# A change to a kernel

A Trainium2 kernel in Tile for eight cores. Each change is traced through the code before it is run; then its result is given, and at the end why.

## The inputs

From the reference program:

~~~python
kernel_name = 'mk_flamingo_gated_d1_seqx_r4_d23034'
~~~

The reference program's inputs, by name, type and shape, before any split over the cores:

~~~text
x: bfloat16 [32, 128, 256]
ctx_1024: bfloat16 [32, 128, 256]
g_xattn: bfloat16 [1]
g_ffn: bfloat16 [1]
L0_xattn_Wi: bfloat16 [256, 256]
L0_xattn_bi: bfloat16 [256]
L0_xattn_Wg: bfloat16 [256, 256]
L0_xattn_bg: bfloat16 [256]
L0_xattn_A: bfloat16 [256, 256]
L0_xattn_Bm: bfloat16 [256, 256]
L0_xattn_Wo: bfloat16 [256, 256]
L0_xattn_bo: bfloat16 [256]
L0_xattn_decay: bfloat16 [1, 16, 1]
L0_ffn_w_shared_in: bfloat16 [256, 512]
L0_ffn_w_shared_out: bfloat16 [256, 256]
L0_ffn_w1_shared: bfloat16 [256, 512]
L0_ffn_w2: bfloat16 [8, 256, 256]
L0_ffn_w_gate: bfloat16 [256, 8]
L0_ffn_gate_bias: bfloat16 [8]
~~~

## The kernel

This version passes the check below.

~~~python
import contextlib
from concourse import mybir
import concourse.bass as bass
dt = mybir.dt
ACT = mybir.ActivationFunctionType
OP = mybir.AluOpType
AX = mybir.AxisListType
BF, F32, F16 = dt.bfloat16, dt.float32, dt.float16
NR = 4
TW = 32
N0, N1 = 8, 5
def input_shard_spec():
    b8 = (("core_a", "core_b", "hbm"), None, None)
    return {"x": b8, "ctx_1024": b8}
def kernel(tc, ins, outs):
    nc = tc.nc
    out = outs[0]
    with contextlib.ExitStack() as es:
        cp = es.enter_context(tc.tile_pool(name="cp", bufs=1))
        wp = es.enter_context(tc.tile_pool(name="wp", bufs=2))
        psz = es.enter_context(tc.tile_pool(name="psz", bufs=1, space=bass.MemoryType.PSUM))
        pst = es.enter_context(tc.tile_pool(name="pst", bufs=4, space=bass.MemoryType.PSUM))
        psa = es.enter_context(tc.tile_pool(name="psa", bufs=2, space=bass.MemoryType.PSUM))
        def psum(shape, dtype=F32, pool=None, tag="t"):
            pool = pool or pst
            return pool.tile(shape, dtype, tag=tag, name=tag)
        x_d, c_d = ins["x"], ins["ctx_1024"]
        xt = [cp.tile([128, 256], BF, name=f"xt{c}") for c in range(NR)]
        ct = [cp.tile([128, 256], BF, name=f"ct{c}") for c in range(NR)]
        wn = {k: cp.tile([128, 2, 256], BF, name="n" + k) for k in ("Wi", "Wg", "A", "Bm", "Wo")}
        wsi = cp.tile([128, 2, 512], BF, name="wsi")
        w1 = cp.tile([128, 2, 512], BF, name="w1")
        wso = cp.tile([128, 2, 256], BF, name="wso")
        w2 = cp.tile([128, 2, 8, 256], BF, name="w2")
        wgt = cp.tile([128, 2, 8], BF, name="wgt")
        wgh = cp.tile([128, 2, 8], BF, name="wgh")
        bias = cp.tile([1, 3, 256], BF, name="bias")
        bos = cp.tile([1, 256], F16, name="bos")
        gbias = cp.tile([1, 8], BF, name="gbias")
        gbh = cp.tile([1, 8], BF, name="gbh")
        dec = cp.tile([128, 2], BF, name="dec")
        g2 = cp.tile([128, 2], BF, name="g2")
        idf = cp.tile([128, 128], F32, name="idf")
        idb = cp.tile([128, 128], BF, name="idb")
        idh = cp.tile([128, 128], F16, name="idh")
        zw = cp.tile([128, 512], BF, name="zw")
        onesr = cp.tile([1, 384], BF, name="onesr")
        onesh = cp.tile([1, 128], F16, name="onesh")
        iot = cp.tile([128, 2, 8], dt.uint32, name="iot")
        act0 = cp.tile([128, 1], F32, name="act0")
        mhalf = cp.tile([128, 1], F32, name="mhalf")
        nc.vector.memset(act0[:], 0.0)
        nc.vector.memset(idf[:], 0.0)
        nc.vector.memset(zw[:], 0.0)
        nc.gpsimd.affine_select(out=idf[:], in_=idf[:], compare_op=OP.not_equal, fill=1.0, base=0,
                                pattern=[[-1, 128]], channel_multiplier=1)
        nc.vector.tensor_copy(idb[:], idf[:])
        nc.vector.tensor_copy(idh[:], idf[:])
        nc.vector.memset(onesr[:], 1.0)
        nc.vector.memset(onesh[:], 1.0)
        nc.vector.memset(mhalf[:], -0.5)
        junk = cp.tile([128, 1], F32, name="junk")
        nc.scalar.activation(junk[:], act0[:], ACT.Silu)
        def load_tok(eng, dst, src, c):
            eng.dma_start(out=dst[:], in_=src[:, TW * c:TW * (c + 1), :].rearrange("b t d -> t b d"))
        def load_w(eng, dst, key, n):
            eng.dma_start(out=dst[:], in_=ins[key][:, :].rearrange("(k p) n -> p k n", p=128))
        load_tok(nc.sync, ct[0], c_d, 0)
        load_tok(nc.scalar, xt[0], x_d, 0)
        dsrc = ins["L0_xattn_decay"]
        load_w(nc.scalar, wn["Wi"], "L0_xattn_Wi", 256)
        for k in range(2):
            nc.sync.dma_start(
                out=dec[:, k:k + 1],
                in_=dsrc[0, 8 * k:8 * k + 8, 0:1].unsqueeze(1).broadcast_to([8, 16, 1]))
        load_w(nc.scalar, wn["Wg"], "L0_xattn_Wg", 256)
        nc.sync.dma_start(out=bias[0:1, 0, :], in_=ins["L0_xattn_bi"][:].unsqueeze(0))
        nc.sync.dma_start(out=bias[0:1, 1, :], in_=ins["L0_xattn_bg"][:].unsqueeze(0))
        load_w(nc.sync, wn["A"], "L0_xattn_A", 256)
        load_w(nc.sync, wn["Bm"], "L0_xattn_Bm", 256)
        for c in range(1, NR):
            load_tok(nc.sync, ct[c], c_d, c)
            load_tok(nc.sync, xt[c], x_d, c)
        nc.gpsimd.dma_start(out=g2[:, 0:1], in_=ins["g_xattn"][:].unsqueeze(0).broadcast_to([128, 1]))
        nc.gpsimd.dma_start(out=g2[:, 1:2], in_=ins["g_ffn"][:].unsqueeze(0).broadcast_to([128, 1]))
        nc.gpsimd.dma_start(out=gbias[0:1, :], in_=ins["L0_ffn_gate_bias"][:].unsqueeze(0))
        load_w(nc.gpsimd, wgt, "L0_ffn_w_gate", 8)
        nc.gpsimd.dma_start(out=bias[0:1, 2, :], in_=ins["L0_xattn_bo"][:].unsqueeze(0))
        load_w(nc.sync, wn["Wo"], "L0_xattn_Wo", 256)
        load_w(nc.sync, wsi, "L0_ffn_w_shared_in", 512)
        load_w(nc.sync, w1, "L0_ffn_w1_shared", 512)
        load_w(nc.sync, wso, "L0_ffn_w_shared_out", 256)
        for k in range(2):
            nc.sync.dma_start(
                out=w2[:, k, :, :],
                in_=ins["L0_ffn_w2"][:, 128 * k:128 * k + 128, :].rearrange("e p c -> p e c"))
        decf = cp.tile([128, 2], F32, name="decf")
        nc.vector.tensor_copy(decf[:], dec[:])
        D0 = cp.tile([128, 2, 4, 3 * TW], F32, name="D0")
        for k in range(2):
            nc.gpsimd.tensor_copy(D0[:, k, :, :].rearrange("p b t -> p (b t)"),
                                  decf[:, k:k + 1].broadcast_to([128, 12 * TW]))
        nc.gpsimd.memset(D0[:, :, :, 0:1], 0.0)
        Da = cp.tile([128, 2, 4, TW], F32, name="Da")
        for k in range(2):
            nc.vector.tensor_copy(Da[:, k, :, :].rearrange("p b t -> p (b t)"),
                                  decf[:, k:k + 1].broadcast_to([128, 4 * TW]))
        nc.vector.memset(Da[:, :, :, 0:1], 0.0)
        TT = {}
        def make_wt(key, outs_):
            p = psum([128, 2, 256], BF)
            for ec in range(2):
                for dc in range(2):
                    nc.tensor.transpose(p[:, dc, 128 * ec:128 * ec + 128],
                                        wn[key][:, ec, 128 * dc:128 * dc + 128], idb[:])
            for name, dty, scale, eng in outs_:
                t = cp.tile([128, 2, 256], dty, name="T" + name)
                if eng is nc.scalar:
                    nc.scalar.activation(t[:], p[:], ACT.Copy, scale=scale)
                else:
                    nc.vector.tensor_scalar(t[:], p[:], scale, None, OP.mult)
                TT[name] = t
        G = cp.tile([128, 2, 512], F16, name="G")
        Phi = cp.tile([128, 2, 512], BF, name="Phi")
        Plo = cp.tile([128, 2, 512], BF, name="Plo")
        u = cp.tile([128, 2, 512], F16, name="u")
        nc.vector.memset(u[:, :, 0:4], 0.0)
        sw = cp.tile([128, 2, 512], F16, name="sw")
        sf = cp.tile([128, 2, 512], F16, name="sf")
        rprev = [None]
        def layernorm_stats(src, nm):
            st = wp.tile([128, 6], F32, name="bst")
            nc.vector.bn_stats(st[:], src)
            mv = wp.tile([128, 2], F32, name="bmv")
            nc.vector.bn_aggr(mv[:], st[:])
            rs = wp.tile([128, 1], F32, name="brs")
            nc.gpsimd.tensor_scalar(rs[:], mv[:, 1:2], 1e-5, None, OP.add)
            nc.gpsimd.tensor_tensor(rs[:], rs[:], mhalf[:], OP.pow)
            return mv, rs
        def head(c0, c1, mid=None):
            nr = c1 - c0
            n, T = 128 * nr, TW * nr
            first = c0 == 0
            w = slice(128 * c0, 128 * c1)
            sfx = "a" if first else "b"
            D = Da if first else D0
            loe = nc.vector if first else nc.gpsimd
            def t32(nm, dty=F32):
                return cp.tile([128, 2, n], dty, name=nm + sfx)
            pc = psum([128, 2, n], BF)
            for k in range(2):
                for c in range(nr):
                    nc.tensor.transpose(pc[:, k, 128 * c:128 * c + 128],
                                        ct[c0 + c][:, 128 * k:128 * k + 128], idb[:])
            kv = cp.tile([128, 2, 4, T], F32, name="kv" + sfx)
            r = cp.tile([128, 2, 4, T], F32, name="r" + sfx)
            for k in range(2):
                nc.scalar.activation(kv[:, k, :, :].rearrange("p b t -> p t b"),
                                     pc[:, k, :].rearrange("p (t b) -> p t b", b=4), ACT.Square)
            for k in range(2):
                if not first:
                    nc.vector.scalar_tensor_tensor(
                        kv[:, k, :, 0:1], rprev[0][:, k, :, TW - 1:TW], decf[:, k:k + 1],
                        kv[:, k, :, 0:1], OP.mult, OP.add)
                nc.vector.tensor_tensor_scan(r[:, k, :, :].rearrange("p b t -> p (b t)"),
                                             D[:, k, :, :].rearrange("p b t -> p (b t)"),
                                             kv[:, k, :, :].rearrange("p b t -> p (b t)"), 0.0, OP.mult, OP.add)
            rprev[0] = r
            qs = []
            for c in range(c0, c1):
                mv, rs = layernorm_stats(xt[c][:], "q")
                q = cp.tile([128, 256], F32, name=f"q{c}")
                if first:
                    nc.vector.tensor_scalar(q[:], xt[c][:], mv[:, 0:1], rs[:], OP.subtract, OP.mult)
                else:
                    nb = wp.tile([128, 1], F32, name="nb")
                    nc.gpsimd.tensor_scalar(nb[:], mv[:, 0:1], rs[:], -1.0, OP.mult, OP.mult)
                    nc.scalar.activation(q[:], xt[c][:], ACT.Identity, bias=nb[:], scale=rs[:])
                qs.append(q)
            ret, rh, rl = t32("ret"), t32("rh", BF), t32("rl", BF)
            for k in range(2):
                pq = psum([128, n])
                for c in range(nr):
                    nc.tensor.transpose(pq[:, 128 * c:128 * c + 128], qs[c][:, 128 * k:128 * k + 128], idf[:])
                nc.vector.tensor_tensor(ret[:, k, :].rearrange("p (t b) -> p t b", b=4),
                                        pq[:].rearrange("p (t b) -> p t b", b=4),
                                        r[:, k, :, :].rearrange("p b t -> p t b"), OP.mult)
                nc.scalar.copy(rh[:, k, :], ret[:, k, :])
                loe.tensor_tensor(rl[:, k, :], ret[:, k, :], rh[:, k, :], OP.subtract)
            def mmul(terms, b=None):
                ps = [psum([128, n]) for m in range(2)]
                st = [True, True]
                if b is not None:
                    for m in range(2):
                        nc.tensor.matmul(ps[m][:], bias[0:1, b, 128 * m:128 * m + 128], onesr[0:1, 0:n],
                                         start=True, stop=False)
                        st[m] = False
                for i, (X, W, k) in enumerate(terms):
                    for m in range(2):
                        nc.tensor.matmul(ps[m][:], TT[W][:, k, 128 * m:128 * m + 128], X[:, k, :],
                                         start=st[m], stop=(i == len(terms) - 1))
                        st[m] = False
                return ps
            pin = mmul([(rh, "Wi", 0), (rl, "Wi", 0), (rh, "Wi", 1), (rl, "Wi", 1)], 0)
            ih, il = t32("ih", BF), t32("il", BF)
            for m in range(2):
                nc.scalar.copy(ih[:, m, :], pin[m][:])
                nc.vector.tensor_tensor(il[:, m, :], pin[m][:], ih[:, m, :], OP.subtract)
            if mid:
                mid()
            pg = mmul([(ih, "Wg", 0), (ih, "Wg", 1), (il, "Wg", 0), (il, "Wg", 1)], 1)
            th, cc, ch, cl = t32("th"), t32("cc"), t32("ch", BF), t32("cl", BF)
            for m in range(2):
                nc.scalar.activation(th[:, m, :], pg[m][:], ACT.Tanh, scale=0.5)
                nc.vector.scalar_tensor_tensor(cc[:, m, :], th[:, m, :], 1.0, pin[m][:], OP.subtract, OP.mult,
                                               reverse0=True)
                nc.scalar.copy(ch[:, m, :], cc[:, m, :])
                loe.tensor_tensor(cl[:, m, :], cc[:, m, :], ch[:, m, :], OP.subtract)
                nc.vector.tensor_scalar(G[:, m, w], th[:, m, :], 1.0, None, OP.add)
            pp = mmul([(ih, "Bm", 0), (ih, "Bm", 1), (il, "Bm", 0), (il, "Bm", 1),
                       (ch, "A", 0), (ch, "A", 1), (cl, "A", 0), (cl, "A", 1)])
            for m in range(2):
                nc.scalar.activation(sw[:, m, w], pp[m][:], ACT.Tanh)
                nc.scalar.copy(Phi[:, m, w], pp[m][:])
                nc.vector.tensor_tensor(Plo[:, m, w], pp[m][:], Phi[:, m, w], OP.subtract)
        def emit_u(c, lo, m=None):
            ms = slice(0, 2) if m is None else slice(m, m + 1)
            hi = 128 * c + 128
            nc.vector.tensor_tensor(u[:, ms, lo + 4:hi], G[:, ms, lo + 4:hi], sw[:, ms, lo:hi - 4], OP.mult)
        badm = cp.tile([128, NR], F32, name="badm")
        zc = [0]
        def first_u(c):
            emit_u(c, 128 * c)
        def sweep(c, a, final):
            b0 = 128 * c
            if c > 0:
                nc.vector.tensor_tensor(u[:, :, b0:b0 + 4], G[:, :, b0:b0 + 4],
                                        (sf if done[c - 1] else sw)[:, :, b0 - 4:b0], OP.mult)
            lo, hi = b0 + 4 * a, b0 + 128
            n = hi - lo
            dst = sf if final else sw
            if c == 0:
                z = [psum([128, 128], F32, psz, f"z{m}") for m in range(2)]
                for m in range(2):
                    nc.tensor.matmul(z[m][:, 0:n], idb[:], Phi[:, m, lo:hi], start=True, stop=False)
                    nc.tensor.matmul(z[m][:, 0:n], idb[:], Plo[:, m, lo:hi], start=False, stop=False)
                for k in range(2):
                    for m in range(2):
                        nc.tensor.matmul(z[m][:, 0:n], TT["A"][:, k, 128 * m:128 * m + 128], u[:, k, lo:hi],
                                         start=False, stop=(k == 1))
                for m in range(2):
                    nc.scalar.activation(dst[:, m, lo:hi], z[m][:, 0:n], ACT.Tanh)
                    if not final:
                        emit_u(c, lo, m)
            else:
                zc[0] ^= 1
                z = psum([128, 2, 128], F32, psz, f"z{zc[0]}")
                nc.tensor.matmul(z[:, :, 0:n], idb[:], Phi[:, :, lo:hi], start=True, stop=False,
                                 skip_group_check=True)
                nc.tensor.matmul(z[:, :, 0:n], idb[:], Plo[:, :, lo:hi], start=False, stop=False,
                                 skip_group_check=True)
                for k in range(2):
                    for m in range(2):
                        nc.tensor.matmul(z[:, m, 0:n], TT["A"][:, k, 128 * m:128 * m + 128], u[:, k, lo:hi],
                                         start=False, stop=(k == 1), skip_group_check=True)
                nc.scalar.activation(dst[:, :, lo:hi], z[:, :, 0:n], ACT.Tanh)
                if not final:
                    emit_u(c, lo)
            if final:
                done[c] = True
        done = [False] * NR
        def check(c):
            w = slice(128 * c, 128 * c + 128)
            d = wp.tile([128, 2, 128], F16, name="d")
            nc.gpsimd.tensor_tensor(d[:], sf[:, :, w], sw[:, :, w], OP.subtract)
            nc.vector.tensor_reduce(badm[:, c:c + 1], d[:], AX.XY, OP.max, apply_absolute_value=True)
        def tail(c):
            w = slice(128 * c, 128 * c + 128)
            py = psum([128, 256], F32, psa, "acc")
            nc.tensor.matmul(py[:], idb[:], xt[c][:], start=True, stop=False, skip_group_check=True)
            nc.tensor.matmul(py[:], onesh[0:1, :], bos[0:1, :], start=False, stop=False, skip_group_check=True)
            for k in range(2):
                nc.tensor.matmul(py[:], sf[:, k, w], TT["Wo"][:, k, :], start=False, stop=(k == 1),
                                 skip_group_check=True)
            mv, rs = layernorm_stats(py[:], "h")
            h = wp.tile([128, 256], F16, name="h")
            nc.vector.tensor_scalar(h[:], py[:], mv[:, 0:1], rs[:], OP.subtract, OP.mult)
            ph = psum([128, 2, 128], F16)
            for k in range(2):
                nc.tensor.transpose(ph[:, k, :], h[:, 128 * k:128 * k + 128], idh[:])
            hT = wp.tile([128, 2, 128], F16, name="hT")
            nc.scalar.copy(hT[:], ph[:])
            pl = psum([128, 8], F32)
            nc.tensor.matmul(pl[:], onesr[0:1, 0:128], gbh[0:1, :], start=True, stop=False)
            for k in range(2):
                nc.tensor.matmul(pl[:], hT[:, k, :], wgh[:, k, :], start=False, stop=(k == 1))
            top = wp.tile([128, 8], F32, name="top")
            nc.vector.max(top[:], pl[:])
            tt = wp.tile([128, 8], F32, name="tt")
            nc.scalar.activation(tt[:], pl[:], ACT.Tanh, bias=top[:, 0:1], scale=-1.0)
            idx = wp.tile([128, 8], dt.uint32, name="idx")
            nc.vector.max_index(idx[:], top[:], pl[:])
            eq = wp.tile([128, 2, 8], F32, name="eq")
            nc.vector.tensor_tensor(eq[:], iot[:], idx[:, 0:2].unsqueeze(2).broadcast_to([128, 2, 8]), OP.is_equal)
            mk = wp.tile([128, 8], F32, name="mk")
            nc.vector.tensor_tensor(mk[:], eq[:, 0, :], eq[:, 1, :], OP.add)
            t1 = wp.tile([128, 8], F32, name="t1")
            nc.vector.tensor_scalar(t1[:], tt[:], 1.0, None, OP.add)
            ex = wp.tile([128, 8], F32, name="ex")
            sm = wp.tile([128, 1], F32, name="sm")
            nc.vector.reciprocal(t1[:], t1[:])
            nc.vector.scalar_tensor_tensor(ex[:], tt[:], 1.0, t1[:], OP.subtract, OP.mult,
                                           accum_out=sm[:])
            rsm = wp.tile([128, 1], F32, name="rsm")
            nc.vector.reciprocal(rsm[:], sm[:])
            we = wp.tile([128, 8], BF, name="we")
            nc.vector.scalar_tensor_tensor(we[:], ex[:], rsm[:], mk[:], OP.mult, OP.mult)
            wb = wp.tile([128, 8, 128], BF, name="wb")
            for hf in range(2):
                pb = psum([128, 4, 128])
                for e in range(4):
                    nc.tensor.matmul(pb[:, e, :], we[:, 4 * hf + e:4 * hf + e + 1].broadcast_to([128, 128]),
                                     idb[:], start=True, stop=True)
                nc.scalar.copy(wb[:, 4 * hf:4 * hf + 4, :], pb[:])
            hid = []
            for j, W in ((1, w1), (0, wsi)):
                pj = psum([128, 4, 128])
                for f in range(4):
                    for k in range(2):
                        nc.tensor.matmul(pj[:, f, :], W[:, k, 128 * f:128 * f + 128], hT[:, k, :],
                                         start=(k == 0), stop=(k == 1))
                sa = wp.tile([128, 2, 128], F32, name=f"sa{j}")
                nc.scalar.activation(sa[:], pj[:, 0:2, :], ACT.Silu)
                hd = wp.tile([128, 2, 128], BF, name=f"hd{j}")
                nc.vector.scalar_tensor_tensor(hd[:], sa[:], tg[:, 1:2], pj[:, 2:4, :], OP.mult, OP.mult)
                hid.append(hd)
            hw = wp.tile([128, 2, 8, 128], BF, name="hw")
            for k in range(2):
                nc.vector.tensor_tensor(hw[:, k, :, :], wb[:],
                                        hid[0][:, k, :].unsqueeze(1).broadcast_to([128, 8, 128]), OP.mult)
            for k in range(2):
                nc.tensor.matmul(py[:], hid[1][:, k, :], wso[:, k, :], start=False, stop=False,
                                 skip_group_check=True)
            for k in range(2):
                for e in range(8):
                    nc.tensor.matmul(py[:], hw[:, k, e, :], w2[:, k, e, :], start=False,
                                     stop=(e == 7 and k == 1), skip_group_check=True)
            o = cp.tile([128, 256], BF, name=f"o{c}")
            nc.scalar.copy(o[:], py[:])
            every = cp.tile([128, 8, 256], BF, name=f"ev{c}")
            with tc.collective(replica_groups=[list(range(8))], shared_outs=[every[:]], sems=1) as cc:
                cc.remote_dma_broadcast_einops(every[:], o[:], remote_sem=cc.sems[0], repeat="R p f -> S p R f")
                cc.wait_inc(cc.sems[0], 16, acquire=[every[:]])
            for b in range(4):
                eng = nc.scalar if (c == NR - 1 and b % 2) else nc.sync
                eng.dma_start(
                    out=out[:, TW * c:TW * c + TW, :].rearrange("(r b) t d -> b t r d", b=4)[b],
                    in_=every[:].rearrange("(t b) r d -> b t r d", b=4)[b])
        for i in range(5):
            pwm = psum([128, 512], F32, psa, "acc")
            nc.tensor.matmul(pwm[:], zw[:, 0:128], zw[:], start=True, stop=True)
        make_wt("Wi", [("Wi", BF, 1.0, nc.scalar)])
        make_wt("Wg", [("Wg", BF, 1.0, nc.scalar)])
        head(0, 1, lambda: (make_wt("A", [("A", BF, 0.5, nc.vector)]), make_wt("Bm", [("Bm", BF, 1.0, nc.scalar)])))
        first_u(0)
        for i in range(1, N0 + 1):
            sweep(0, 0 if i == N0 else i, i == N0)
        head(1, NR)
        tg = cp.tile([128, 2], F32, name="tg")
        nc.scalar.activation(tg[:], g2[:], ACT.Tanh)
        make_wt("Wo", [("Wo", F16, tg[:, 0:1], nc.vector)])
        nc.gpsimd.iota(iot[:], pattern=[[0, 2], [1, 8]], base=0, channel_multiplier=0)
        nc.vector.tensor_scalar(bos[:], bias[0:1, 2, :], tg[0:1, 0:1], None, OP.mult)
        nc.vector.tensor_scalar(wgh[:], wgt[:], 0.5, None, OP.mult)
        nc.vector.tensor_scalar(gbh[:], gbias[:], 0.5, None, OP.mult)
        for c in range(1, NR):
            first_u(c)
        for i in range(N1):
            for c in range(1, NR):
                if i >= c - 1:
                    sweep(c, 0, i == N1 - 1)
        for c in range(NR):
            tail(c)
            check(c)
~~~

## The check

Each version is built for the chip and then run in the instruction-level simulator with its race detector on. The run must end, and the outputs must be finite and agree with the reference within bounds. A version can fail by a data race, a semaphore race, a deadlock, NaN or inf, wrong values, a read of memory that it has not written, or a refusal by the build. The simulator fills memory that was never written with NaN and refuses most reads of bytes that still belong to an earlier tile. Tile gives a tile its slot at its first write; tiles of one tag take their slots in the order in which the code first writes them, while other ready work may be reordered; a deadlock over slots is found when the kernel is built.

## Change 1, to the kernel above

~~~diff
--- before.py
+++ after.py
@@ -21,6 +21,7 @@
         psz = es.enter_context(tc.tile_pool(name="psz", bufs=1, space=bass.MemoryType.PSUM))
         pst = es.enter_context(tc.tile_pool(name="pst", bufs=4, space=bass.MemoryType.PSUM))
         psa = es.enter_context(tc.tile_pool(name="psa", bufs=2, space=bass.MemoryType.PSUM))
+        es.enter_context(tc.manual_schedule())
         def psum(shape, dtype=F32, pool=None, tag="t"):
             pool = pool or pst
             return pool.tile(shape, dtype, tag=tag, name=tag)
@@ -51,22 +52,22 @@
         mhalf = cp.tile([128, 1], F32, name="mhalf")
         nc.vector.memset(act0[:], 0.0)
         nc.vector.memset(idf[:], 0.0)
-        nc.vector.memset(zw[:], 0.0)
         nc.gpsimd.affine_select(out=idf[:], in_=idf[:], compare_op=OP.not_equal, fill=1.0, base=0,
                                 pattern=[[-1, 128]], channel_multiplier=1)
+        nc.gpsimd.memset(mhalf[:], -0.5)
+        nc.gpsimd.memset(onesr[:], 1.0)
+        nc.gpsimd.memset(onesh[:], 1.0)
+        nc.vector.memset(zw[:], 0.0)
         nc.vector.tensor_copy(idb[:], idf[:])
         nc.vector.tensor_copy(idh[:], idf[:])
-        nc.vector.memset(onesr[:], 1.0)
-        nc.vector.memset(onesh[:], 1.0)
-        nc.vector.memset(mhalf[:], -0.5)
         junk = cp.tile([128, 1], F32, name="junk")
-        nc.scalar.activation(junk[:], act0[:], ACT.Silu)
         def load_tok(eng, dst, src, c):
             eng.dma_start(out=dst[:], in_=src[:, TW * c:TW * (c + 1), :].rearrange("b t d -> t b d"))
         def load_w(eng, dst, key, n):
             eng.dma_start(out=dst[:], in_=ins[key][:, :].rearrange("(k p) n -> p k n", p=128))
         load_tok(nc.sync, ct[0], c_d, 0)
         load_tok(nc.scalar, xt[0], x_d, 0)
+        nc.scalar.activation(junk[:], act0[:], ACT.Silu)
         dsrc = ins["L0_xattn_decay"]
         load_w(nc.scalar, wn["Wi"], "L0_xattn_Wi", 256)
         for k in range(2):
@@ -94,18 +95,6 @@
             nc.sync.dma_start(
                 out=w2[:, k, :, :],
                 in_=ins["L0_ffn_w2"][:, 128 * k:128 * k + 128, :].rearrange("e p c -> p e c"))
-        decf = cp.tile([128, 2], F32, name="decf")
-        nc.vector.tensor_copy(decf[:], dec[:])
-        D0 = cp.tile([128, 2, 4, 3 * TW], F32, name="D0")
-        for k in range(2):
-            nc.gpsimd.tensor_copy(D0[:, k, :, :].rearrange("p b t -> p (b t)"),
-                                  decf[:, k:k + 1].broadcast_to([128, 12 * TW]))
-        nc.gpsimd.memset(D0[:, :, :, 0:1], 0.0)
-        Da = cp.tile([128, 2, 4, TW], F32, name="Da")
-        for k in range(2):
-            nc.vector.tensor_copy(Da[:, k, :, :].rearrange("p b t -> p (b t)"),
-                                  decf[:, k:k + 1].broadcast_to([128, 4 * TW]))
-        nc.vector.memset(Da[:, :, :, 0:1], 0.0)
         TT = {}
         def make_wt(key, outs_):
             p = psum([128, 2, 256], BF)
@@ -124,19 +113,21 @@
         Phi = cp.tile([128, 2, 512], BF, name="Phi")
         Plo = cp.tile([128, 2, 512], BF, name="Plo")
         u = cp.tile([128, 2, 512], F16, name="u")
-        nc.vector.memset(u[:, :, 0:4], 0.0)
         sw = cp.tile([128, 2, 512], F16, name="sw")
         sf = cp.tile([128, 2, 512], F16, name="sf")
         rprev = [None]
         def layernorm_stats(src, nm):
-            st = wp.tile([128, 6], F32, name="bst")
+            st = cp.tile([128, 6], F32, name="bst" + nm)
             nc.vector.bn_stats(st[:], src)
-            mv = wp.tile([128, 2], F32, name="bmv")
+            mv = cp.tile([128, 2], F32, name="bmv" + nm)
             nc.vector.bn_aggr(mv[:], st[:])
-            rs = wp.tile([128, 1], F32, name="brs")
+            rs = cp.tile([128, 1], F32, name="brs" + nm)
             nc.gpsimd.tensor_scalar(rs[:], mv[:, 1:2], 1e-5, None, OP.add)
             nc.gpsimd.tensor_tensor(rs[:], rs[:], mhalf[:], OP.pow)
             return mv, rs
+        decf = cp.tile([128, 2], F32, name="decf")
+        D0 = cp.tile([128, 2, 4, 3 * TW], F32, name="D0")
+        Da = cp.tile([128, 2, 4, TW], F32, name="Da")
         def head(c0, c1, mid=None):
             nr = c1 - c0
             n, T = 128 * nr, TW * nr
@@ -147,28 +138,39 @@
             loe = nc.vector if first else nc.gpsimd
             def t32(nm, dty=F32):
                 return cp.tile([128, 2, n], dty, name=nm + sfx)
+            kv = cp.tile([128, 2, 4, T], F32, name="kv" + sfx)
+            r = cp.tile([128, 2, 4, T], F32, name="r" + sfx)
             pc = psum([128, 2, n], BF)
             for k in range(2):
                 for c in range(nr):
                     nc.tensor.transpose(pc[:, k, 128 * c:128 * c + 128],
                                         ct[c0 + c][:, 128 * k:128 * k + 128], idb[:])
-            kv = cp.tile([128, 2, 4, T], F32, name="kv" + sfx)
-            r = cp.tile([128, 2, 4, T], F32, name="r" + sfx)
-            for k in range(2):
                 nc.scalar.activation(kv[:, k, :, :].rearrange("p b t -> p t b"),
                                      pc[:, k, :].rearrange("p (t b) -> p t b", b=4), ACT.Square)
+            stats = []
+            for c in range(c0, c1):
+                stats.append(layernorm_stats(xt[c][:], f"q{c}"))
+            if first:
+                nc.vector.tensor_copy(decf[:], dec[:])
+                for k in range(2):
+                    nc.vector.tensor_copy(Da[:, k, :, :].rearrange("p b t -> p (b t)"),
+                                          decf[:, k:k + 1].broadcast_to([128, 4 * TW]))
+                nc.vector.memset(Da[:, :, :, 0:1], 0.0)
+            yield
             for k in range(2):
                 if not first:
                     nc.vector.scalar_tensor_tensor(
                         kv[:, k, :, 0:1], rprev[0][:, k, :, TW - 1:TW], decf[:, k:k + 1],
                         kv[:, k, :, 0:1], OP.mult, OP.add)
+                    if k == 1:
+                        yield
                 nc.vector.tensor_tensor_scan(r[:, k, :, :].rearrange("p b t -> p (b t)"),
                                              D[:, k, :, :].rearrange("p b t -> p (b t)"),
                                              kv[:, k, :, :].rearrange("p b t -> p (b t)"), 0.0, OP.mult, OP.add)
             rprev[0] = r
             qs = []
             for c in range(c0, c1):
-                mv, rs = layernorm_stats(xt[c][:], "q")
+                mv, rs = stats[c - c0]
                 q = cp.tile([128, 256], F32, name=f"q{c}")
                 if first:
                     nc.vector.tensor_scalar(q[:], xt[c][:], mv[:, 0:1], rs[:], OP.subtract, OP.mult)
@@ -177,52 +179,78 @@
                     nc.gpsimd.tensor_scalar(nb[:], mv[:, 0:1], rs[:], -1.0, OP.mult, OP.mult)
                     nc.scalar.activation(q[:], xt[c][:], ACT.Identity, bias=nb[:], scale=rs[:])
                 qs.append(q)
+            yield
             ret, rh, rl = t32("ret"), t32("rh", BF), t32("rl", BF)
+            pqs = []
             for k in range(2):
                 pq = psum([128, n])
                 for c in range(nr):
                     nc.tensor.transpose(pq[:, 128 * c:128 * c + 128], qs[c][:, 128 * k:128 * k + 128], idf[:])
+                pqs.append(pq)
+            for k in range(2):
                 nc.vector.tensor_tensor(ret[:, k, :].rearrange("p (t b) -> p t b", b=4),
-                                        pq[:].rearrange("p (t b) -> p t b", b=4),
+                                        pqs[k][:].rearrange("p (t b) -> p t b", b=4),
                                         r[:, k, :, :].rearrange("p b t -> p t b"), OP.mult)
                 nc.scalar.copy(rh[:, k, :], ret[:, k, :])
+                if not first:
+                    yield
+            for k in range(2):
                 loe.tensor_tensor(rl[:, k, :], ret[:, k, :], rh[:, k, :], OP.subtract)
-            def mmul(terms, b=None):
+            def mm_begin(b=None):
                 ps = [psum([128, n]) for m in range(2)]
-                st = [True, True]
                 if b is not None:
                     for m in range(2):
                         nc.tensor.matmul(ps[m][:], bias[0:1, b, 128 * m:128 * m + 128], onesr[0:1, 0:n],
                                          start=True, stop=False)
-                        st[m] = False
-                for i, (X, W, k) in enumerate(terms):
+                return ps
+            def mm_add(ps, X, W, start=False, stop=False):
+                for k in range(2):
                     for m in range(2):
                         nc.tensor.matmul(ps[m][:], TT[W][:, k, 128 * m:128 * m + 128], X[:, k, :],
-                                         start=st[m], stop=(i == len(terms) - 1))
-                        st[m] = False
-                return ps
-            pin = mmul([(rh, "Wi", 0), (rl, "Wi", 0), (rh, "Wi", 1), (rl, "Wi", 1)], 0)
+                                         start=start and k == 0, stop=stop and k == 1)
+            pin = mm_begin(0)
+            mm_add(pin, rh, "Wi")
+            if first:
+                make_wt("Wg", [("Wg", BF, 1.0, nc.scalar)])
+            mm_add(pin, rl, "Wi", stop=True)
             ih, il = t32("ih", BF), t32("il", BF)
             for m in range(2):
                 nc.scalar.copy(ih[:, m, :], pin[m][:])
                 nc.vector.tensor_tensor(il[:, m, :], pin[m][:], ih[:, m, :], OP.subtract)
             if mid:
                 mid()
-            pg = mmul([(ih, "Wg", 0), (ih, "Wg", 1), (il, "Wg", 0), (il, "Wg", 1)], 1)
+            yield
+            pg = mm_begin(1)
+            mm_add(pg, ih, "Wg")
+            mm_add(pg, il, "Wg", stop=True)
             th, cc, ch, cl = t32("th"), t32("cc"), t32("ch", BF), t32("cl", BF)
             for m in range(2):
                 nc.scalar.activation(th[:, m, :], pg[m][:], ACT.Tanh, scale=0.5)
+            for m in range(2):
                 nc.vector.scalar_tensor_tensor(cc[:, m, :], th[:, m, :], 1.0, pin[m][:], OP.subtract, OP.mult,
                                                reverse0=True)
                 nc.scalar.copy(ch[:, m, :], cc[:, m, :])
+                if not first:
+                    yield
+            for m in range(2):
                 loe.tensor_tensor(cl[:, m, :], cc[:, m, :], ch[:, m, :], OP.subtract)
+            for m in range(2):
                 nc.vector.tensor_scalar(G[:, m, w], th[:, m, :], 1.0, None, OP.add)
-            pp = mmul([(ih, "Bm", 0), (ih, "Bm", 1), (il, "Bm", 0), (il, "Bm", 1),
-                       (ch, "A", 0), (ch, "A", 1), (cl, "A", 0), (cl, "A", 1)])
+            pp = mm_begin()
+            mm_add(pp, ih, "Bm", start=True)
+            mm_add(pp, il, "Bm")
+            if not first:
+                yield
+            mm_add(pp, ch, "A")
+            mm_add(pp, cl, "A", stop=True)
             for m in range(2):
                 nc.scalar.activation(sw[:, m, w], pp[m][:], ACT.Tanh)
+            for m in range(2):
                 nc.scalar.copy(Phi[:, m, w], pp[m][:])
+                if first:
+                    emit_u(0, 0, m)
                 nc.vector.tensor_tensor(Plo[:, m, w], pp[m][:], Phi[:, m, w], OP.subtract)
+            yield
         def emit_u(c, lo, m=None):
             ms = slice(0, 2) if m is None else slice(m, m + 1)
             hi = 128 * c + 128
@@ -282,7 +310,8 @@
             for k in range(2):
                 nc.tensor.matmul(py[:], sf[:, k, w], TT["Wo"][:, k, :], start=False, stop=(k == 1),
                                  skip_group_check=True)
-            mv, rs = layernorm_stats(py[:], "h")
+            mv, rs = layernorm_stats(py[:], f"h{c}")
+            yield
             h = wp.tile([128, 256], F16, name="h")
             nc.vector.tensor_scalar(h[:], py[:], mv[:, 0:1], rs[:], OP.subtract, OP.mult)
             ph = psum([128, 2, 128], F16)
@@ -290,31 +319,49 @@
                 nc.tensor.transpose(ph[:, k, :], h[:, 128 * k:128 * k + 128], idh[:])
             hT = wp.tile([128, 2, 128], F16, name="hT")
             nc.scalar.copy(hT[:], ph[:])
+            yield
             pl = psum([128, 8], F32)
             nc.tensor.matmul(pl[:], onesr[0:1, 0:128], gbh[0:1, :], start=True, stop=False)
             for k in range(2):
                 nc.tensor.matmul(pl[:], hT[:, k, :], wgh[:, k, :], start=False, stop=(k == 1))
             top = wp.tile([128, 8], F32, name="top")
             nc.vector.max(top[:], pl[:])
+            idx = wp.tile([128, 8], dt.uint32, name="idx")
+            nc.vector.max_index(idx[:], top[:], pl[:])
             tt = wp.tile([128, 8], F32, name="tt")
             nc.scalar.activation(tt[:], pl[:], ACT.Tanh, bias=top[:, 0:1], scale=-1.0)
-            idx = wp.tile([128, 8], dt.uint32, name="idx")
-            nc.vector.max_index(idx[:], top[:], pl[:])
+            def inproj(W):
+                pj = psum([128, 4, 128])
+                for f in range(4):
+                    for k in range(2):
+                        nc.tensor.matmul(pj[:, f, :], W[:, k, 128 * f:128 * f + 128], hT[:, k, :],
+                                         start=(k == 0), stop=(k == 1))
+                sa = wp.tile([128, 2, 128], F32, name="sa")
+                nc.scalar.activation(sa[:], pj[:, 0:2, :], ACT.Silu)
+                return pj, sa
+            def hidden(pj, sa, j):
+                hd = wp.tile([128, 2, 128], BF, name=f"hd{j}")
+                nc.vector.scalar_tensor_tensor(hd[:], sa[:], tg[:, 1:2], pj[:, 2:4, :], OP.mult, OP.mult)
+                return hd
+            p1 = inproj(w1)
             eq = wp.tile([128, 2, 8], F32, name="eq")
             nc.vector.tensor_tensor(eq[:], iot[:], idx[:, 0:2].unsqueeze(2).broadcast_to([128, 2, 8]), OP.is_equal)
             mk = wp.tile([128, 8], F32, name="mk")
             nc.vector.tensor_tensor(mk[:], eq[:, 0, :], eq[:, 1, :], OP.add)
+            yield
             t1 = wp.tile([128, 8], F32, name="t1")
             nc.vector.tensor_scalar(t1[:], tt[:], 1.0, None, OP.add)
+            nc.vector.reciprocal(t1[:], t1[:])
             ex = wp.tile([128, 8], F32, name="ex")
             sm = wp.tile([128, 1], F32, name="sm")
-            nc.vector.reciprocal(t1[:], t1[:])
-            nc.vector.scalar_tensor_tensor(ex[:], tt[:], 1.0, t1[:], OP.subtract, OP.mult,
-                                           accum_out=sm[:])
+            nc.vector.scalar_tensor_tensor(ex[:], tt[:], 1.0, t1[:], OP.subtract, OP.mult, accum_out=sm[:])
             rsm = wp.tile([128, 1], F32, name="rsm")
             nc.vector.reciprocal(rsm[:], sm[:])
             we = wp.tile([128, 8], BF, name="we")
             nc.vector.scalar_tensor_tensor(we[:], ex[:], rsm[:], mk[:], OP.mult, OP.mult)
+            h1 = hidden(*p1, 1)
+            p0 = inproj(wsi)
+            yield
             wb = wp.tile([128, 8, 128], BF, name="wb")
             for hf in range(2):
                 pb = psum([128, 4, 128])
@@ -322,29 +369,21 @@
                     nc.tensor.matmul(pb[:, e, :], we[:, 4 * hf + e:4 * hf + e + 1].broadcast_to([128, 128]),
                                      idb[:], start=True, stop=True)
                 nc.scalar.copy(wb[:, 4 * hf:4 * hf + 4, :], pb[:])
-            hid = []
-            for j, W in ((1, w1), (0, wsi)):
-                pj = psum([128, 4, 128])
-                for f in range(4):
-                    for k in range(2):
-                        nc.tensor.matmul(pj[:, f, :], W[:, k, 128 * f:128 * f + 128], hT[:, k, :],
-                                         start=(k == 0), stop=(k == 1))
-                sa = wp.tile([128, 2, 128], F32, name=f"sa{j}")
-                nc.scalar.activation(sa[:], pj[:, 0:2, :], ACT.Silu)
-                hd = wp.tile([128, 2, 128], BF, name=f"hd{j}")
-                nc.vector.scalar_tensor_tensor(hd[:], sa[:], tg[:, 1:2], pj[:, 2:4, :], OP.mult, OP.mult)
-                hid.append(hd)
+            h0 = hidden(*p0, 0)
+            yield
             hw = wp.tile([128, 2, 8, 128], BF, name="hw")
             for k in range(2):
-                nc.vector.tensor_tensor(hw[:, k, :, :], wb[:],
-                                        hid[0][:, k, :].unsqueeze(1).broadcast_to([128, 8, 128]), OP.mult)
-            for k in range(2):
-                nc.tensor.matmul(py[:], hid[1][:, k, :], wso[:, k, :], start=False, stop=False,
+                nc.tensor.matmul(py[:], h0[:, k, :], wso[:, k, :], start=False, stop=False,
                                  skip_group_check=True)
-            for k in range(2):
-                for e in range(8):
-                    nc.tensor.matmul(py[:], hw[:, k, e, :], w2[:, k, e, :], start=False,
-                                     stop=(e == 7 and k == 1), skip_group_check=True)
+            for hf in range(2):
+                e0 = 4 * hf
+                for k in range(2):
+                    nc.vector.tensor_tensor(hw[:, k, e0:e0 + 4, :], wb[:, e0:e0 + 4, :],
+                                            h1[:, k, :].unsqueeze(1).broadcast_to([128, 4, 128]), OP.mult)
+                    for e in range(e0, e0 + 4):
+                        nc.tensor.matmul(py[:], hw[:, k, e, :], w2[:, k, e, :], start=False,
+                                         stop=(e == 7 and k == 1), skip_group_check=True)
+            yield
             o = cp.tile([128, 256], BF, name=f"o{c}")
             nc.scalar.copy(o[:], py[:])
             every = cp.tile([128, 8, 256], BF, name=f"ev{c}")
@@ -356,29 +395,55 @@
                 eng.dma_start(
                     out=out[:, TW * c:TW * c + TW, :].rearrange("(r b) t d -> b t r d", b=4)[b],
                     in_=every[:].rearrange("(t b) r d -> b t r d", b=4)[b])
-        for i in range(5):
+        for i in range(4):
             pwm = psum([128, 512], F32, psa, "acc")
             nc.tensor.matmul(pwm[:], zw[:, 0:128], zw[:], start=True, stop=True)
+        tg = cp.tile([128, 2], F32, name="tg")
+        def run(g, n=1):
+            for _ in range(n):
+                next(g, None)
+        h0 = head(0, 1, lambda: (make_wt("A", [("A", BF, 0.5, nc.vector)]),
+                                 make_wt("Bm", [("Bm", BF, 1.0, nc.scalar)])))
+        run(h0)
         make_wt("Wi", [("Wi", BF, 1.0, nc.scalar)])
-        make_wt("Wg", [("Wg", BF, 1.0, nc.scalar)])
-        head(0, 1, lambda: (make_wt("A", [("A", BF, 0.5, nc.vector)]), make_wt("Bm", [("Bm", BF, 1.0, nc.scalar)])))
-        first_u(0)
+        nc.vector.memset(u[:, :, 0:4], 0.0)
+        for k in range(2):
+            nc.gpsimd.tensor_copy(D0[:, k, :, :].rearrange("p b t -> p (b t)"),
+                                  decf[:, k:k + 1].broadcast_to([128, 12 * TW]))
+        nc.gpsimd.memset(D0[:, :, :, 0:1], 0.0)
+        nc.gpsimd.iota(iot[:], pattern=[[0, 2], [1, 8]], base=0, channel_multiplier=0)
+        run(h0, 9)
+        hB = head(1, NR)
         for i in range(1, N0 + 1):
+            run(hB)
             sweep(0, 0 if i == N0 else i, i == N0)
-        head(1, NR)
-        tg = cp.tile([128, 2], F32, name="tg")
-        nc.scalar.activation(tg[:], g2[:], ACT.Tanh)
+            if i == 3:
+                nc.scalar.activation(tg[:], g2[:], ACT.Tanh)
+                nc.vector.tensor_scalar(bos[:], bias[0:1, 2, :], tg[0:1, 0:1], None, OP.mult)
+                nc.vector.tensor_scalar(wgh[:], wgt[:], 0.5, None, OP.mult)
+                nc.vector.tensor_scalar(gbh[:], gbias[:], 0.5, None, OP.mult)
+        run(hB, 20)
         make_wt("Wo", [("Wo", F16, tg[:, 0:1], nc.vector)])
-        nc.gpsimd.iota(iot[:], pattern=[[0, 2], [1, 8]], base=0, channel_multiplier=0)
-        nc.vector.tensor_scalar(bos[:], bias[0:1, 2, :], tg[0:1, 0:1], None, OP.mult)
-        nc.vector.tensor_scalar(wgh[:], wgt[:], 0.5, None, OP.mult)
-        nc.vector.tensor_scalar(gbh[:], gbias[:], 0.5, None, OP.mult)
+        tails = [tail(c) for c in range(NR)]
         for c in range(1, NR):
             first_u(c)
         for i in range(N1):
             for c in range(1, NR):
                 if i >= c - 1:
                     sweep(c, 0, i == N1 - 1)
-        for c in range(NR):
-            tail(c)
-            check(c)
+            run(tails[0])
+        check(0)
+        run(tails[0])
+        run(tails[1], 2)
+        run(tails[0])
+        run(tails[1])
+        for i in range(10):
+            run(tails[2])
+            run(tails[1])
+            if i > 1:
+                run(tails[3])
+            if i == 4:
+                check(1)
+                check(2)
+                check(3)
+        run(tails[3], 10)
~~~

### Trace

1. The hunks, in order.
 - `tc.manual_schedule()` is entered over the whole body.
 - Memsets of `mhalf`, `onesr`, `onesh` go to gpsimd; the `zw` memset and the `junk` Silu move.
 - `decf`, `D0`, `Da` fills move: the first and last into `head`'s first part, `D0` after it.
 - `layernorm_stats` tiles go to `cp`, one name per caller.
 - `head` becomes a generator; `mmul` splits into `mm_begin`/`mm_add`; "Wg" is transposed inside it; tag "t" of `pst`.
 - `emit_u(0, 0, m)` goes into `head`.
 - `tail` becomes a generator with six yields; `sa0`/`sa1` become one tag `sa`; `hw` is built in halves; `py` stays on tag "acc" of `psa`, bufs=2.
 - The driver interleaves `hB` with the sweeps of chunk 0, and four tails with each other. Warm-up matmuls go from five to four.

2. Moved constants. Who writes them before use? `onesr`, `onesh` and `mhalf` are whole-tile SBUF memsets on gpsimd, which the Trainium skill allows there, and they precede every reader in the code. `u[:, :, 0:4]` is zeroed after `run(h0)` and before the sweeps; `emit_u(0, 0, m)` fills columns 4 to 127 from `G` and `sw`, both written above it for both m. `decf` and `Da` are written in `h0`'s first part, the scan follows in its second, and `D0` is filled between. Closed by that order.

3. `mm_add` flags. `pin` and `pg` start with the bias matmul, `start=True`; `pp` has `start=start and k == 0` on each m, and stop falls on `cl`, k=1. All products of each sum are present. `cl` is read after both halves are written. Nothing lost.

4. Slots of tag "t" (4) in the first head. Live in code order: `pc`; then "Wi"; two `pq`; then `pin` twice with "Wg" (3); then "A" and "Bm" (at most 4); then `pg` twice beside `pin` (4); `pp` only after `cc` has read `pin` and `th` has read `pg`. Would a strict rotation block "Bm" on `pin`? The earlier code also held `pin` across "A", "Bm" and two `pg`, which a strict rotation would have blocked as well; slots are taken from whichever are free. Four are enough.

5. `hB` runs. Eight runs inside the chunk-0 loop reach: first part; scan k=0; scan k=1 and `q`; `pq`, ret 0; ret 1; `pin`; `pg` with cc 0; cc 1. The peak is 2 `pin` + 2 `pg` = 4. `run(hB, 20)` finishes `pp`, `sw`, `Phi`, `Plo` before `first_u(1)`. The sweeps use only `psz`. `rprev[0]` holds `h0`'s `r` since `run(h0, 9)`. Sound.

6. Rotating `wp` tiles with 2 slots. `hT` lives from part 2 to part 4: tail 1 ends part 4 at loop i=0, tail 2 writes its own at i=1, tail 3 at i=3. `hd1` lives from part 4 to part 6: tail 1 at i=0 to 2, tail 2 from i=3. `sa` is read in the part after its write. No third holder arises there. The `hw` halves write `e0:e0 + 4` before the four matmuls that read them, and stop falls on e=7, k=1, which is last. Fine.

7. Tag "acc", 2 slots. `py` is first written by a tail's first run and last read by `nc.scalar.copy(o[:], py[:])`, which comes after the sixth yield, so in the seventh run. Counting runs:
 - Tail 0: five in the sweep loop, one after `check(0)`, one after `run(tails[1], 2)`: seven. `py0` is then free.
 - Tail 1: 2 + 1 = 3 before the last loop.
 - i=0: tail 2 run 1 takes `py0`'s slot; tail 1 run 4.
 - i=1: tail 2 run 2; tail 1 run 5.
 - i=2: tail 2 run 3; tail 1 run 6; then `if i > 1: run(tails[3])`, tail 3 run 1.
 
 At that point `py1` has had its last matmul but not its `o` copy, and `py2` is in use until its own seventh run at i=6. `py3` is a third live tile for two slots.

8. Can the wait for `py3` be met? The first matmul into `py3` needs `py1`'s `o` copy. That copy is emitted at i=3, after tail 2's run 4 of the same trip. Run 4 of tail 2 emits `p0 = inproj(wsi)`: eight matmuls on PE, then a Silu on ACT reading them. In code order PE holds: `py3` matmuls, then tail 2's inproj. ACT holds: tail 2's Silu, then tail 1's `o` copy. So `py3` waits for the copy, the copy stands behind the Silu, the Silu waits for the inproj, and the inproj stands behind `py3`. The Trainium skill's PSUM page gives ACT a strict FIFO queue, and its TensorE page keeps matmuls in program order, with only weight loads pulled ahead. The cycle is therefore closed once the emitted order is the code's order.

9. Could the order be altered? Under free scheduling the `o` copy of tail 1 is ready after run 6 and could be taken before tail 3's first matmul, as the unchanged kernel allows. The added `tc.manual_schedule()` is what takes that freedom away, by its name; its body is not printed. The interleaving by generators also only has meaning if the written order is kept.

10. Remaining places. "t" tiles in the last loop: at i=2 tail 2 holds `p1` (its `pl` is done), tail 1 holds none across, tail 3's first run takes none; no shortage. `check(1..3)` reads `sf` and `sw`, written in the finished sweeps. `tg` and `wgh` are written before the first tail runs. The added `cp` tiles are a few bytes each.

11. Weighing. Values, flags and first writes hold. The slot cycle on "acc" is fixed by run counts, present on every schedule that keeps the written order, and would be met when the kernel is built. The one doubt is whether the manual schedule still lets the ready `o` copy move ahead. The forecast is a deadlock over `py3`'s slot.

Verdict before the run: it deadlocks (chance of passing: 17 in 100).

### Result

The version deadlocked.

~~~text
concourse.bass_interp.DeadlockException: Deadlock detected!
Tile acc_985 (needed by I-986, InstMatmult from kernel.py::308) is waiting for a slot of tag 'acc' (without tag= or offset=, a tile's tag is its name) of pool 'psa' (bufs=2); all of that tag's slots are held by acc_824, acc_880.
If the tiles on a line above must be live at the same time, raise bufs= for their tag or give some of them another tag.
Core 0, ins I-987, InstMatmult from kernel.py::309 deadlocked waiting for instruction I-986, InstMatmult from kernel.py::308 to start in instruction I-987
Core 0, ins I-988, InstMatmult from kernel.py::311 deadlocked waiting for instruction I-987, InstMatmult from kernel.py::309 to start in instruction I-988
Core 0, ins I-989, InstMatmult from kernel.py::311 deadlocked waiting for instruction I-988, InstMatmult from kernel.py::311 to start in instruction I-989
Core 0, ins I-991, InstBNStats from kernel.py::121 deadlocked waiting for instruction I-989, InstMatmult from kernel.py::311 to complete in instruction I-991
Core 0, ins I-993, InstBNStatsAggregate from kernel.py::123 deadlocked waiting for instruction I-991, InstBNStats from kernel.py::121 to complete in instruction I-993
Core 0, ins I-995, InstTensorScalarPtr from kernel.py::125 deadlocked waiting for instruction I-993, InstBNStatsAggregate from kernel.py::123 to complete in instruction I-995
Core 0, ins I-996, InstTensorTensor from kernel.py::126 deadlocked waiting for instruction I-995, InstTensorScalarPtr from kernel.py::125 to complete in instruction I-996
Core 0, ins I-998, InstTensorScalarPtr from kernel.py::353 deadlocked waiting for instruction I-993, InstBNStatsAggregate from kernel.py::123 to start in instruction I-998
Core 0, ins I-999, InstReciprocal from kernel.py::354 deadlocked waiting for instruction I-998, InstTensorScalarPtr from kernel.py::353 to complete in instruction I-999
Core 0, ins I-1002, InstTensorScalarPtr from kernel.py::357 deadlocked wa
~~~

## Trying a fix

Steps 7 and 8 found it: acc_985, needed by I-986 at line 308, is `py3`; holders acc_824 and acc_880 are likely `py1` and `py2`, for tag 'acc', bufs=2. `if i > 1:` starts tail 3 one trip before tail 1's copy; the start must follow it.

~~~diff
--- before.py
+++ after.py
@@ -441,5 +441,5 @@
             run(tails[2])
             run(tails[1])
-            if i > 1:
+            if i > 2:
                 run(tails[3])
             if i == 4:
~~~

At i=3 tail 1's seventh run emits its `o` copy before tail 3's first run, so two accumulators suffice. Tail 3 gets seven runs in trips 3 to 9 and still finishes. Its `hT` and `hd1` start at i=4 and i=6, after tail 1 has ended, and tag "t" stays below four. The remaining risk is a fault hidden behind the deadlock, in the collectives or values; none shows in the recount. Chance of passing: 90 in 100.

The patched version passed the check.

The run confirms that tail 3 starting at i=3 ends the deadlock; the patched version was not run on a chip. The patch cures the fault and gives up one trip of tail 3's overlap with tails 1 and 2. "the start must follow it" is too strong: after the sweeps the `psz` tags z0 and z1 are free and could hold a late `py`. The message gives no names for the holders, but the pass bears `py1` and `py2` out: had `py2` been the waiting tile, an edit that moves only tail 3 would have changed nothing, and before `py3` only `py1` and `py2` have no `o` copy written.

## Why change 1 failed

The rule, shown by the message, is that a tile of a tag whose `bufs` slots are all held waits at its first write. With the written order kept, the read that frees a slot must not stand behind work that needs an instruction written after the waiting one on its engine. The kernel before the change wrote each `tail(c)` out to its end before the next, so in the code no copy of `py` stood behind work of a later tail.

On a chip. The build stops while the instructions are being ordered, so no program exists and nothing reaches a chip.

The trace in hindsight. The forecast of a deadlock was right, and by the real cause. Steps 7 and 8 decided it, and their run counts hold on recount.

Step 9 rested on the unprinted body of `manual_schedule`, taken "by its name". The result settles that doubt: I-998, of tail 2, waits for I-993, of tail 3, to start, so written order was kept on Vector. The last sentence of step 9 is too strong: tiles of one tag are first written in code order in any case, so the interleaving fixes the order of slots without a kept schedule too. Step 8 named only PE and ACT; the message adds Vector and Pool to the instructions held up, and it is cut off before any ACT instruction, so the ACT part of the cycle is read from the code. The patched version passed, which supports the closures of steps 2 to 5, and those of steps 6 and 10 apart from the trips they give for tail 3, which the patch moved.

To carry over. When sequential stages become interleaved generators under a kept order, count the runs of each up to the last read of its PSUM tile, and compare the number live at each new first write with `bufs`. If it is exceeded, check whether the freeing read stands, on its engine, behind work that needs an instruction written after the waiting one on the waiting engine.
